# Cross-attention and MoE kernel: softmax denominators inverted over 64 partitions, and side jobs, low-part splits and statistics rescheduled inside each attention group

A Trainium2 kernel in raw Bass, reviewed for correctness before it was run.

## The reference

~~~python
import numpy as np
import jax
import jax.numpy as jnp
def _softmax(x, axis=-1):
    return jax.nn.softmax(x, axis=axis)
def _gelu(x):
    return jax.nn.gelu(x, approximate=True)
def _silu(x):
    return jax.nn.silu(x)
def _sigmoid(x):
    return jax.nn.sigmoid(x)
def _layernorm(x, axis=-1, eps=1e-05):
    m = jnp.mean(x, axis=axis, keepdims=True)
    v = jnp.var(x, axis=axis, keepdims=True)
    return (x - m) / jnp.sqrt(v + eps)
def _scatter_add(tgt, idx, src, axis=0):
    return tgt.at[idx].add(src)
def _segment_sum(src, seg, n):
    return jax.ops.segment_sum(src, seg, n)
kernel_name = 'mk_xattn_ffn_d1_seqx_r8_5ba744'
def setup_inputs(seed: int=0):
    np.random.seed(seed)
    _w = jnp.asarray
    def _rec_inputs():
        import jax
        import jax.numpy as jnp
        _rk = jax.random.key(seed)
        x = -7.109e-05 + 0.9999 * jax.random.normal(jax.random.fold_in(_rk, 1), (16, 256, 128), jnp.float32)
        _lenS = 256 - jax.random.randint(jax.random.fold_in(_rk, 7), (16,), 0, max(1, 256 // 4) + 1, jnp.int32)
        _lenS2 = 1601 - jax.random.randint(jax.random.fold_in(_rk, 8), (16,), 0, max(1, 1601 // 4) + 1, jnp.int32)
        _ctx_768P = jax.random.normal(jax.random.fold_in(_rk, 11), (16, 16, 96), jnp.float32)
        _ctx_768c = jax.random.dirichlet(jax.random.fold_in(_rk, 511), 0.3 * jnp.ones((16,), jnp.float32), (16, 1601))
        _ctx_768t = jnp.einsum('bsk,bkd->bsd', _ctx_768c, _ctx_768P)
        _ctx_768t = _ctx_768t * jax.lax.rsqrt(jnp.mean(jnp.square(_ctx_768t)) + 1e-12) * 0.953939
        ctx_768 = 0.000486113 + 1.00014 * (_ctx_768t + 0.3 * jax.random.normal(jax.random.fold_in(_rk, 611), (16, 1601, 96), jnp.float32))
        return (x, ctx_768)
    x, ctx_768 = _rec_inputs()
    def _L0_xattn_setup():
        import jax, jax.numpy as jnp
        import numpy as np
        HEADS = 16
        DIM_HEAD = 64
        SCALE = DIM_HEAD ** (-0.5)
        key = jax.random.key(seed)
        ks = jax.random.split(key, 7)
        B, Nq, Dq = (16, 512, 128)
        Nc, Dc = (77, 96)
        inner = HEADS * DIM_HEAD
        return {'x': jax.random.normal(ks[0], (B, Nq, Dq), jnp.float32), 'context': jax.random.normal(ks[1], (B, Nc, Dc), jnp.float32), 'Wq': jax.random.normal(ks[2], (Dq, inner), jnp.float32) * Dq ** (-0.5), 'Wk': jax.random.normal(ks[3], (Dc, inner), jnp.float32) * Dc ** (-0.5), 'Wv': jax.random.normal(ks[4], (Dc, inner), jnp.float32) * Dc ** (-0.5), 'Wo': jax.random.normal(ks[5], (inner, Dq), jnp.float32) * inner ** (-0.5), 'bo': jnp.zeros((Dq,), jnp.float32)}
    _L0_xattn_all = _L0_xattn_setup()
    _L0_xattn_in = {k: v for k, v in _L0_xattn_all.items() if k in ('Wq', 'Wk', 'Wv', 'Wo', 'bo')}
    del _L0_xattn_all
    def _L0_ffn_setup():
        import jax, jax.numpy as jnp
        import numpy as np
        from jax import lax
        B, S, H = (2, 128, 128)
        I = 64
        E = 32
        TOP_K = 4
        N_GROUP = 4
        TOPK_GROUP = 2
        SCALE = 2.5
        N_SHARED = 2
        SH_I = I * N_SHARED
        def _route(tokens, router_weight, router_bias):
            logits = tokens.astype(jnp.float32) @ router_weight.astype(jnp.float32).T
            scores = jax.nn.sigmoid(logits)
            sfc = scores + router_bias[None, :]
            T = tokens.shape[0]
            grp = sfc.reshape(T, N_GROUP, E // N_GROUP)
            group_scores = lax.top_k(grp, 2)[0].sum(-1)
            _, gidx = lax.top_k(group_scores, TOPK_GROUP)
            gmask = jax.nn.one_hot(gidx, N_GROUP, dtype=sfc.dtype).sum(1)
            smask = jnp.broadcast_to(gmask[:, :, None], (T, N_GROUP, E // N_GROUP)).reshape(T, E)
            tmp = jnp.where(smask > 0, sfc, 0.0)
            _, topk_idx = lax.top_k(tmp, TOP_K)
            topk_w = jnp.take_along_axis(scores, topk_idx, axis=1)
            topk_w = topk_w / (topk_w.sum(-1, keepdims=True) + 1e-20)
            topk_w = topk_w * SCALE
            return (topk_idx, topk_w)
        key = jax.random.key(seed)
        ks = jax.random.split(key, 10)
        std = 0.02
        return {'hidden_states': jax.random.normal(ks[0], (B, S, H), jnp.float32), 'router_weight': jax.random.normal(ks[1], (E, H), jnp.float32) * std, 'router_bias': jnp.zeros((E,), jnp.float32), 'gate_w': jax.random.normal(ks[2], (E, I, H), jnp.float32) * std, 'up_w': jax.random.normal(ks[3], (E, I, H), jnp.float32) * std, 'down_w': jax.random.normal(ks[4], (E, H, I), jnp.float32) * std, 'shared_gate_w': jax.random.normal(ks[5], (SH_I, H), jnp.float32) * std, 'shared_up_w': jax.random.normal(ks[6], (SH_I, H), jnp.float32) * std, 'shared_down_w': jax.random.normal(ks[7], (H, SH_I), jnp.float32) * std}
    _L0_ffn_all = _L0_ffn_setup()
    _L0_ffn_in = {k: v for k, v in _L0_ffn_all.items() if k in ('router_weight', 'router_bias', 'gate_w', 'up_w', 'down_w', 'shared_gate_w', 'shared_up_w', 'shared_down_w')}
    del _L0_ffn_all
    return {'x': x, 'ctx_768': ctx_768, 'L0_xattn_Wq': _L0_xattn_in['Wq'], 'L0_xattn_Wk': _L0_xattn_in['Wk'], 'L0_xattn_Wv': _L0_xattn_in['Wv'], 'L0_xattn_Wo': _L0_xattn_in['Wo'], 'L0_xattn_bo': _L0_xattn_in['bo'], 'L0_ffn_router_weight': _L0_ffn_in['router_weight'], 'L0_ffn_router_bias': _L0_ffn_in['router_bias'], 'L0_ffn_gate_w': _L0_ffn_in['gate_w'], 'L0_ffn_up_w': _L0_ffn_in['up_w'], 'L0_ffn_down_w': _L0_ffn_in['down_w'], 'L0_ffn_shared_gate_w': _L0_ffn_in['shared_gate_w'], 'L0_ffn_shared_up_w': _L0_ffn_in['shared_up_w'], 'L0_ffn_shared_down_w': _L0_ffn_in['shared_down_w']}
def reference(x, ctx_768, L0_xattn_Wq, L0_xattn_Wk, L0_xattn_Wv, L0_xattn_Wo, L0_xattn_bo, L0_ffn_router_weight, L0_ffn_router_bias, L0_ffn_gate_w, L0_ffn_up_w, L0_ffn_down_w, L0_ffn_shared_gate_w, L0_ffn_shared_up_w, L0_ffn_shared_down_w):
    import jax
    import jax.numpy as jnp
    def _L0_xattn_ref(x, context, Wq, Wk, Wv, Wo, bo):
        import jax, jax.numpy as jnp
        import numpy as np
        HEADS = 16
        DIM_HEAD = 64
        SCALE = DIM_HEAD ** (-0.5)
        B, Nq, _ = x.shape
        Nc = context.shape[1]
        q = (x @ Wq).reshape(B, Nq, HEADS, DIM_HEAD).transpose(0, 2, 1, 3)
        k = (context @ Wk).reshape(B, Nc, HEADS, DIM_HEAD).transpose(0, 2, 1, 3)
        v = (context @ Wv).reshape(B, Nc, HEADS, DIM_HEAD).transpose(0, 2, 1, 3)
        sim = jnp.einsum('bhid,bhjd->bhij', q, k) * SCALE
        attn = jax.nn.softmax(sim, axis=-1)
        out = jnp.einsum('bhij,bhjd->bhid', attn, v)
        out = out.transpose(0, 2, 1, 3).reshape(B, Nq, HEADS * DIM_HEAD)
        return out @ Wo + bo
    def _L0_ffn_ref(hidden_states, router_weight, router_bias, gate_w, up_w, down_w, shared_gate_w, shared_up_w, shared_down_w):
        import jax, jax.numpy as jnp
        import numpy as np
        from jax import lax
        B, S, H = (2, 128, 128)
        I = 64
        E = 32
        TOP_K = 4
        N_GROUP = 4
        TOPK_GROUP = 2
        SCALE = 2.5
        N_SHARED = 2
        SH_I = I * N_SHARED
        def _route(tokens, router_weight, router_bias):
            logits = tokens.astype(jnp.float32) @ router_weight.astype(jnp.float32).T
            scores = jax.nn.sigmoid(logits)
            sfc = scores + router_bias[None, :]
            T = tokens.shape[0]
            grp = sfc.reshape(T, N_GROUP, E // N_GROUP)
            group_scores = lax.top_k(grp, 2)[0].sum(-1)
            _, gidx = lax.top_k(group_scores, TOPK_GROUP)
            gmask = jax.nn.one_hot(gidx, N_GROUP, dtype=sfc.dtype).sum(1)
            smask = jnp.broadcast_to(gmask[:, :, None], (T, N_GROUP, E // N_GROUP)).reshape(T, E)
            tmp = jnp.where(smask > 0, sfc, 0.0)
            _, topk_idx = lax.top_k(tmp, TOP_K)
            topk_w = jnp.take_along_axis(scores, topk_idx, axis=1)
            topk_w = topk_w / (topk_w.sum(-1, keepdims=True) + 1e-20)
            topk_w = topk_w * SCALE
            return (topk_idx, topk_w)
        tokens = hidden_states.reshape(-1, H)
        topk_idx, topk_w = _route(tokens, router_weight, router_bias)
        gate_vals = jax.nn.silu(jnp.einsum('th,eih->tei', tokens, gate_w))
        up_vals = jnp.einsum('th,eih->tei', tokens, up_w)
        hidden_vals = gate_vals * up_vals
        expert_out = jnp.einsum('tei,ehi->teh', hidden_vals, down_w)
        sel = jnp.take_along_axis(expert_out, topk_idx[:, :, None], axis=1)
        mixed = (sel * topk_w[:, :, None].astype(sel.dtype)).sum(1)
        mixed = mixed.reshape(hidden_states.shape)
        sg = jax.nn.silu(jnp.einsum('bsh,ih->bsi', hidden_states, shared_gate_w))
        su = jnp.einsum('bsh,ih->bsi', hidden_states, shared_up_w)
        shared = jnp.einsum('bsi,hi->bsh', sg * su, shared_down_w)
        return mixed + shared
    x = x + _L0_xattn_ref(_layernorm(x, axis=-1), ctx_768, L0_xattn_Wq, L0_xattn_Wk, L0_xattn_Wv, L0_xattn_Wo, L0_xattn_bo)
    x = x + _L0_ffn_ref(_layernorm(x, axis=-1), L0_ffn_router_weight, L0_ffn_router_bias, L0_ffn_gate_w, L0_ffn_up_w, L0_ffn_down_w, L0_ffn_shared_gate_w, L0_ffn_shared_up_w, L0_ffn_shared_down_w)
    return x
_drawn_inputs = setup_inputs
def setup_inputs(seed=0):
    import zlib
    import numpy as np
    out = dict(_drawn_inputs(seed))
    spreads = {'L0_xattn_bo': (0.0, 0.1), 'L0_ffn_router_bias': (0.0, 0.8)}
    factors = {'L0_ffn_router_weight': 8.0,
     'L0_ffn_gate_w': 8.0,
     'L0_ffn_up_w': 8.0,
     'L0_ffn_down_w': 8.0,
     'L0_ffn_shared_gate_w': 8.0,
     'L0_ffn_shared_up_w': 8.0,
     'L0_ffn_shared_down_w': 8.0}
    for name, (base, spread) in spreads.items():
        noise = np.random.default_rng([zlib.crc32(name.encode()), seed]).standard_normal(out[name].shape)
        drawn = base * np.exp(spread * noise) if base else spread * noise
        out[name] = jnp.asarray(drawn.astype(out[name].dtype))
    for name, factor in factors.items():
        out[name] = (out[name] * factor).astype(out[name].dtype)
    return out
~~~

## The kernel before

This version passed the check below.

Parts that the change does not touch are left out, as marked.

~~~python
from contextlib import ExitStack
import concourse.bass as bass
from concourse import mybir
ALU = mybir.AluOpType
ACT = mybir.ActivationFunctionType
AX = mybir.AxisListType
F32 = mybir.dt.float32
F32R = mybir.dt.float32r
P = 128
BANK = 512
TOP_K, N_EGROUP, TOPK_EGROUP, ROUTE_SCALE = 4, 4, 2, 2.5
EPS = 1e-5
BIG = 1e30
def xattn_moe(nc, x, ctx_keys, ctx_turned, last_keys, attn_w, bo, router_wT, router_b, moe_w, w_rows, r_rows, out):
    T, D = x.shape[1], x.shape[2]
    B, DC, KEYS = ctx_turned.shape
    NC = KEYS - 1
    NQ = T * P // B
    DH, H = 64, 16
    E = router_wT.shape[1]
    NP = moe_w.shape[1]
    SCALE = float(DH) ** -0.5
    assert D == P and NQ == 2 * P and E == 32 and NP == E // 2 + 1
    GH = 4
    GQ = GH * NQ
    NGB = H // GH
    NG = B * NGB
    FULL = NC // P
    TAIL = NC - FULL * P
    S = FULL + 1
    MAXW = NC // 4
    NT = GQ // P
    NM = 4 * NT
    NCH = T // 4
    OW = DC + 1
    assert TAIL == P // 2 and NC % 4 == 0
    stack = ExitStack()
    with stack:
        def sb(where, name, shape, dt=F32):
            return where.enter_context(nc.sbuf_tensor(name, shape, dt))
        def sem(name):
            return stack.enter_context(nc.semaphore(name))
        x1 = sb(stack, "x1", [P, T + 4, D])
        ident = sb(stack, "ident", [P, P])
        x2T = sb(stack, "x2T", [P, B * NQ])
        w_new = sb(stack, "w_new", [P, 2 * E])
        w_turned = sb(stack, "w_turned", [P, 2, 2 * E])
        w_rep = [sb(stack, "w_rep0", [P, 4, BANK])]
        B_hi = sb(stack, "B_hi", [P, NGB, 3, P], F32R)
        with ExitStack() as whole:
            B_raw = sb(whole, "B_raw", [P, NGB, 3, P])
        B_lo = sb(stack, "B_lo", [P, NGB, 3, P], F32R)
        oT = sb(stack, "oT", [OW, GQ])
        r_rep = sb(stack, "r_rep", [DC, GQ])
        o_hi = sb(stack, "o_hi", [P, 3, NQ], F32R)
        with ExitStack() as whole:
            o_all = sb(whole, "o_all", [P, 3, NQ])
        o_lo = sb(stack, "o_lo", [P, 3, NQ], F32R)
        y_sum = sb(stack, "y_sum", [P, NQ])
        den = sb(stack, "den", [NT, P])
        rwT = sb(stack, "rwT", [P, E])
        rb_rows = sb(stack, "rb_rows", [P, E])
        earlier = sb(stack, "earlier", [P, N_EGROUP, N_EGROUP])
        power = sb(stack, "power", [P, 4])
        stats = sb(stack, "stats", [P, 4, 6])
        moments = sb(stack, "moments", [P, 4, 2])
        var_eps = sb(stack, "var_eps", [P, 4])
        rstd = sb(stack, "rstd", [P, 4])
        xn = sb(stack, "xn", [P, 4, D])
        x2f = sb(stack, "x2f", [P, 2 * P])
        e_row = sb(stack, "e_row", [NT, 2, P])
        last_T = sb(stack, "last_T", [OW, B])
        B_sum = sb(stack, "B_sum", [OW, D])
        B_rest = sb(stack, "B_rest", [DC, D])
        spare = sb(stack, "spare", [P, 1])
        pool_spare = sb(stack, "pool_spare", [P, 1])
        ex = sb(stack, "ex", [P, 2, E])
        ra = sb(stack, "ra", [P, 2, E])
        sigmoid = sb(stack, "sigmoid", [P, 2, E])
        choice = sb(stack, "choice", [P, 2, E + TOP_K])
        struck = sb(stack, "struck", [P, 2, E + TOP_K])
        top8 = sb(stack, "top8", [P, 2 * N_EGROUP, 8])
        best8 = sb(stack, "best8", [P, 2, 8])
# ... lines 84 to 96 left out
        for half in range(2):
            cT_hi.append(sb(att, f"cT_hi{half}", [OW, NC + TAIL], F32R))
            cT_lo.append(sb(att, f"cT_lo{half}", [DC, FULL * P], F32R))
            v_hi.append(sb(att, f"v_hi{half}", [P, S, OW], F32R))
            v_lo.append(sb(att, f"v_lo{half}", [P, S, OW], F32R))
            qT_hi.append(sb(att, f"qT_hi{half}", [OW, GQ], F32R))
            qT_lo.append(sb(att, f"qT_lo{half}", [DC, GQ], F32R))
        m_part = sb(att, "m_part", [P, NT, 5])
        m_neg = sb(att, "m_neg", [P, NT])
        m_row = sb(att, "m_row", [NT, P], F32R)
        neg_last = sb(att, "neg_last", [DC, 1])
        with ExitStack() as early:
            aw = sb(early, "aw", [P, H // 2, 448])
            A_raw = sb(early, "A_raw", [P, NGB, 3, P])
        p_full = sb(att, "p_full", [P, 2, GQ])
        p_hi = sb(att, "p_hi", [P, 4, GQ], F32R)
        p_lo = sb(att, "p_lo", [P, 3, GQ], F32R)
        s_half = sb(att, "s_half", [TAIL, GQ])
        att.close()
        moe = stack.enter_context(ExitStack())
# ... lines 117 to 129 left out
        st = stack.enter_context(nc.psum_tensor("st", [P, 2, 2, BANK], F32))
        op = stack.enter_context(nc.psum_tensor("op", [P, 2, BANK], F32))
        side = stack.enter_context(nc.psum_tensor("side", [P, 2, BANK], F32))
# ... lines 133 to 169 left out
        s_sum = sem("half_tile_scores_summed")
        s_el = sem("last_key_exponentials_kept")
        s_dl = sem("denominators_landed")
        s_rd = sem("inverted_denominators_stored")
        s_rr = sem("spread_denominators_landed")
        s_on = sem("output_divided")
# ... lines 176 to 183 left out
        s_lo_pool = sem("probabilities_lo_kept_by_pool")
        s_pv = sem("output_accumulated")
        s_oe = sem("output_kept")
        s_rc = sem("denominators_inverted")
        s_wh = sem("moe_weights_hi_kept")
        s_wl = sem("moe_weights_lo_kept")
        s_wd = sem("turned_routing_weights_stored")
        s_wb = [sem(f"spread_routing_weights_{part}_landed") for part in range(4)]
        s_xxh = sem("x2_hi_kept")
        s_xxl = sem("x2_lo_kept")
        s_ga = sem("gate_made")
        s_up = sem("up_and_weights_made")
        s_si = sem("gate_activated")
        s_gm = sem("gate_times_up_made")
        s_hd = sem("hidden_made")
        s_hh = sem("hidden_hi_kept")
        s_hl = sem("hidden_lo_kept")
        s_dn = sem("hidden_projected")
        s_yk = sem("turned_output_kept")
        s_yt = sem("output_turned_back")
        s_fin = sem("chunk_finished")
        s_out = sem("chunk_stored")
        both = lambda t: t.rearrange("p a b -> p (a b)")
        PLACES = {2: ("MM", "M"), 3: ("MM", "M"), 4: ("MM", "MM"), 5: ("MM", "M"), 6: ("MM", "M"),
                  7: ("MM", "MM"), 8: ("MM", "MM"), 9: ("MM", "MM"), 10: ("MM", "MM"), 11: ("", "T"),
                  12: ("Z", "Q", "Q")}
        EXTRA = {1: {3: "V", 5: "U"}, 2: {5: "L", 3: "N"}, 3: {5: "R"}}
        KINDS = "MULNRZVTQ"
        JOBS0 = 6
        J0_X, J0_Q, J0_Q1, J0_T = 0, 1, 3, 5
        def places(g):
            i = g % NGB
            drop = {0: "Z", 1: "V", NG - 2: "LQ", NG - 1: "MTQ"}.get(g, "")
            at = {t: (ab[0], ab[1] + EXTRA.get(i, {}).get(t, ""), *ab[2:]) for t, ab in PLACES.items()}
            return {t: tuple("".join(o for o in part if o not in drop) for part in ab) for t, ab in at.items()}
        order = ["".join("".join(parts) for parts in places(g).values()) for g in range(NG)]
        first_job = [JOBS0 + sum(len(o) for o in order[:g]) for g in range(NG + 1)]
        JOBS_END = first_job[NG]
        def jobs_at(g):
            return {kind: [first_job[g] + j for j, o in enumerate(order[g]) if o == kind] for kind in KINDS}
        def turns(body):
            for b in range(B):
                for i in range(NGB):
                    body(b, i, b * NGB + i)
        def bank(j):
            return side[:, j % 2, :]
        HALF = 6
        def tile_of(s):
            return s if s < HALF else FULL if s == HALF else s - 1
        def step_of(tile):
            return tile if tile < HALF else tile + 1
        def rows(s):
            return TAIL if s == HALF else P
        DT = DC // 3
        def stacked(tile, n, banks):
            return [(tile[:, n, 0:2, 0:DC], banks[:, :, 0:DC]),
                    (tile[:, n, 2, 0:DC], banks[:, 0, DC:2 * DC]),
                    (tile[:, n, :, DC:P], banks[:, 1, DC:2 * DC].rearrange("p (k m) -> p k m", k=3))]
        def unstacked(tile, where, k):
            last = slice(3 * NQ, GQ)
            if k == 0:
                return [(tile[0:DC, 0:BANK], where[0:DC, :]),
                        (tile[0:DT, last], where[DC:P, 0:NQ]),
                        (tile[DT:2 * DT, last], where[DC:P, NQ:BANK])]
            return [(tile[0:DC, BANK:3 * NQ], where[0:DC, 0:NQ]),
                    (tile[2 * DT:DC, last], where[DC:P, 0:NQ])]
        POOL_STEPS = (3, 5, 7, 9, 11)
        DVE_STEPS = tuple(s for s in range(S) if s not in POOL_STEPS)
        def slot(s):
            return 3 if s == HALF else tile_of(s) % 3
        def wait_rest(eng, g, s):
            if s < 0:
                g, s = g - 1, s + S
            if g >= 0:
                mine, done = (POOL_STEPS, s_lo_pool) if s in POOL_STEPS else (DVE_STEPS, s_lo)
                eng.wait_ge(done, g * len(mine) + mine.index(s) + 1)
        PIECES = (slice(0, 3), slice(3, 6), slice(6, 9), slice(9, 13))
        def hslot(g):
            return g % 4
        block = stack.enter_context(nc.Block())
        @block.sync
        def _(sp):
            sp.dma_start(x1[:, 2:4, :], x[:, 0:2, :]).then_inc(s_x, 16)
            sp.dma_start(aw[:, 0:2, :], attn_w[:, 0:2, :]).then_inc(s_w[0], 16)
            sp.dma_start(keys_tur[:, :], ctx_turned[0]).then_inc(s_tur, 16)
            sp.dma_start(aw[:, 2:4, :], attn_w[:, 2:4, :]).then_inc(s_w[1], 16)
            sp.dma_start(keys_nat[:, :, :], ctx_keys[0]).then_inc(s_nat, 16)
            sp.dma_start(aw[:, 4:8, :], attn_w[:, 4:8, :]).then_inc(s_w[2], 16)
            sp.wait_ge(s_const, 1)
            sp.dma_start(B_sum[DC:OW, :], bo).then_inc(s_bo, 16)
            sp.dma_start(last_T[:, :], last_keys).then_inc(s_bo, 16)
            sp.dma_start(x1[:, 4:T + 2, :], x[:, 2:T, :]).then_inc(s_xr, 16)
            sp.dma_start(rwT[:, :], router_wT).then_inc(s_rl, 16)
            sp.dma_start(rb_rows[:, :], router_b.to_broadcast([P, E])).then_inc(s_rl, 16)
            def load_context(batch, pieces_split):
                sp.wait_ge(s_v, pieces_split)
                sp.dma_start(keys_tur[:, :], ctx_turned[batch]).then_inc(s_tur, 16)
                sp.dma_start(keys_nat[:, :, :], ctx_keys[batch]).then_inc(s_nat, 16)
            def send_max_row(used, slot):
                sp.wait_ge(s_drain, used)
                sp.dma_start(qT_hi[slot][DC:OW, :].bitcast(F32).rearrange("o (a b) -> o a b", b=P),
                             m_row[:, :].bitcast(F32)).then_inc(s_ml, 16)
            def send_denominators(g):
                sp.wait_ge(s_oe, g + 1)
                sp.dma_start(den[:, :], oT[DC:OW, :].rearrange("o (a b) -> o a b", b=P)).then_inc(s_dl, 16)
            def spread_inverted(g):
                sp.wait_ge(s_rc, 2 * g + 2)
                sp.dma_start(r_rows[g % 2].rearrange("(a b) -> a b", b=P), den[:, :]).then_inc(s_rd, 16)
                sp.wait_ge(s_rd, 16 * (g + 1))
                sp.wait_ge(s_on, g)
                sp.dma_start(r_rep[:, :], r_rows[g % 2:g % 2 + 1, :].to_broadcast([DC, GQ])).then_inc(s_rr, 16)
            load_context(1, NGB)
            send_max_row(J0_T + 1, 0)
            def load_moe_weights(part, lo, hi):
                sp.dma_start(gud_raw[:, lo:hi, :, :], moe_w[:, lo:hi, :, :]).then_inc(s_mw[part], 16)
            def store_routing(batch):
                sp.wait_ge(s_rw, batch + 1)
                c, first = batch // 2, batch % 2 * 2 * P
                for run in range(4):
                    rows = w_rows[c, :, first:first + 2 * P].rearrange("e (t r j) -> e t r j", t=2, r=4)
                    sp.dma_start(rows[:, :, run, :],
                                 w_turned[run * E:(run + 1) * E, batch % 2, :].rearrange("e (t j) -> e t j", t=2)).then_inc(s_wd, 16)
            def spread_routing(c, part):
                if part == 0:
                    sp.wait_ge(s_wd, 128 * (c + 1))
                for half in range(2):
                    rows = w_rows[c, 8 * part + half:8 * part + 8:2, :].rearrange("(o e) t -> o e t", o=1)
                    sp.dma_start(w_rep[part][half * DH:(half + 1) * DH, :, :],
                                 rows.to_broadcast([DH, 4, BANK])).then_inc(s_wb[part], 16)
            def body(b, i, g):
                if g:
# ... lines 315 to 354 left out
        def _(pool):
# ... lines 356 to 374 left out
            for half in range(2):
                link(pool.memset(cT_hi[half][DC:OW, 0:NC].bitcast(F32), 1.0))
                link(pool.memset(cT_hi[half][DC:OW, NC:].bitcast(F32), 0.0))
            for half in range(2):
                pool.memset(v_hi[half][:, :, DC:OW].bitcast(F32), 1.0)
                pool.memset(v_lo[half][:, :, DC:OW].bitcast(F32), 0.0)
            pool.memset(sigmoid[:, :, :], 0.0)
            pool.memset(g_sum[:, :, :], 0.0)
# ... lines 383 to 417 left out
                if i == 0:
                    pool.wait_ge(s_nat, 16 * (b + 2))
                    pool.wait_ge(s_tur, 16 * (b + 2))
                shift(slice(i * MAXW, (i + 1) * MAXW), PIECES[i]).then_inc(s_ss, 1)
            def piece_hi(b, i, g):
                other, cols = (b + 1) % 2, slice(i * MAXW, (i + 1) * MAXW)
                pool.wait_ge(s_ss, g + 2)
                if i == 0 and g:
                    pool.wait_ge(s_oe, g)
                pool.tensor_copy(cT_hi[other][0:DC, cols], keys_tur[:, cols])
                pool.tensor_copy(v_hi[other][:, PIECES[i], 0:DC], keys_nat[:, PIECES[i], :]).then_inc(s_sh, 1)
            def piece_lo(b, i, g):
                pool.wait_ge(s_sh, g + 2)
                split_lo((b + 1) % 2, slice(i * MAXW, (i + 1) * MAXW), PIECES[i]).then_inc(s_v, 1)
            def x2_rest(c):
                pool.wait_ge(s_xxh, c + 1)
                pool.tensor_tensor(x2_lo[:, c % 2, :], x2T[:, c * BANK:(c + 1) * BANK],
                                   x2_hi[:, c % 2, :].bitcast(F32), ALU.subtract).then_inc(s_xxl, 1)
            def body(b, i, g):
                for s in POOL_STEPS:
                    pool.wait_ge(s_ex, g * S + s + 1)
                    pool.tensor_tensor(p_lo[:, slot(s), :], p_full[:, (g * S + s) % 2, :],
                                       p_hi[:, slot(s), :].bitcast(F32), ALU.subtract).then_inc(s_lo_pool, 1)
                    if s == 11 and i == 1:
                        deviations(b + 2, slice(0, 4))
                    if s == 9 and g == 0:
                        pool.tensor_copy(B_hi[:, :, :, :], B_raw[:, :, :, :]).then_inc(s_Bh, 1)
                    if s == 9 and g == 1:
                        pool.wait_ge(s_bs, 1)
                        pool.wait_ge(s_Bh, 1)
                        pool.tensor_tensor(B_lo[:, :, :, :], B_raw[:, :, :, :], B_hi[:, :, :, :].bitcast(F32),
                                           ALU.subtract).then_inc(s_Bl, 1)
                    if b < B - 1 and s < 9:
                        {3: piece_shifted, 5: piece_hi, 7: piece_lo}[s](b, i, g)
                    elif g == NG - 1 and s == 7:
                        x2_rest(0)
            turns(body)
            for c in range(NCH):
                for q in range(NP):
                    g = c * NP + q
                    pool.wait_ge(s_hh, g + 1)
                    pool.tensor_tensor(h_lo[:, hslot(g), :], hid[:, hslot(g), :], h_hi[:, hslot(g), :].bitcast(F32),
                                       ALU.subtract).then_inc(s_hl, 1)
                    if c == 1 and q == 10:
                        deviations(B + 2, slice(2, 4))
                    if q == 9 and c + 1 < NCH:
                        x2_rest(c + 1)
        @block.tensor
        def _(pe):
# ... lines 467 to 495 left out
            def max_scores(where, k, slot, par):
                tile, part = k % (NT), k // (NT)
                return pe.matmul(where[:, 0:MAXW], qT_hi[slot][0:DC, tile * P:(tile + 1) * P],
                                 cT_hi[par][0:DC, part * MAXW:(part + 1) * MAXW], start=True, stop=True)
            def turn_maxima(where):
                pe.transpose(where[0:NT, 0:P], m_neg[:, :], ident[:, :]).then_inc(s_fill, 1)
            def taken_off(where, batch):
                pe.matmul(where[:, 0:D], last_T[:, batch:batch + 1].to_broadcast([OW, P]), B_sum[:, :],
                          start=True, stop=True).then_inc(s_fill, 1)
            turn_tokens(bank(J0_X), 1, 0)
# ... lines 506 to 514 left out
            for k in range(0, NM, 2):
# ... lines 516 to 521 left out
                for j in range(2):
                    tile, part = u % (NT), u // (NT) * 2 + j
                    mm = pe.matmul(where[:, j, 0:MAXW], qT_hi[0][0:DC, tile * P:(tile + 1) * P],
                                   cT_hi[0][0:DC, part * MAXW:(part + 1) * MAXW], start=True, stop=True)
# ... lines 526 to 560 left out
            def weigh(s, par):
                tile = tile_of(s)
                halves = [slice(j * BANK, (j + 1) * BANK) for j in range(2)]
                for j in range(2):
                    pe.matmul(op[0:OW, j, :], v_hi[par][:, tile, :], p_hi[:, slot(s), halves[j]],
                              start=(s == 0), stop=False)
                for j in range(2):
                    pe.matmul(op[0:OW, j, :], v_hi[par][:, tile, :], p_lo[:, slot(s), halves[j]],
                              start=False, stop=False)
                for j in range(2):
                    mm = pe.matmul(op[0:OW, j, :], v_lo[par][:, tile, :], p_hi[:, slot(s), halves[j]],
                                   start=False, stop=(s == S - 1))
                mm.then_inc(s_pv, 1)
            def weigh_half(par):
                halves = [slice(j * BANK, (j + 1) * BANK) for j in range(2)]
                for j in range(2):
                    pe.matmul(op[0:OW, j, :], v_hi[par][:, FULL, :], p_hi[:, slot(HALF), halves[j]],
                              start=False, stop=False)
                for j in range(2):
                    mm = pe.matmul(op[0:OW, j, :], v_lo[par][:, FULL, :], p_hi[:, slot(HALF), halves[j]],
                                   start=False, stop=False)
                mm.then_inc(s_pv, 1)
# ... lines 583 to 596 left out
            def body(b, i, g):
# ... lines 598 to 600 left out
                made = dict.fromkeys(KINDS, 0)
                def side_jobs(kinds):
                    for kind in kinds:
                        k = made[kind]
# ... lines 605 to 608 left out
                        if kind == "M":
                            if k == 0:
                                pe.wait_ge(s_qh, 2 * g + 4)
                            if i == NGB - 1 and k in (0, 3 * NT):
                                pe.wait_ge(s_sh, g + (1 if k == 0 else 2))
                            max_scores(where, k, (i + 1) % 2, next_par).then_inc(s_fill, 1)
# ... lines 615 to 641 left out
                def pv(s):
# ... lines 643 to 647 left out
                    else:
                        weigh(s, par)
                at = places(g)
                for t in range(2, S):
                    qk(t)
                    side_jobs(at[t][0])
                    pv(t - 2)
                    side_jobs(at[t][1])
                pv(S - 2)
                if g == NG - 1:
                    pv(S - 1)
                    return
                side_jobs(at[S - 1][2])
                pe.wait_ge(s_ml, 16 * (g + 2))
                pe.wait_ge(s_ex, n + (S - 1))
# ... lines 663 to 738 left out
        def _(act):
            def tokens_hi(where, half, count):
                act.wait_ge(s_fill, count)
                act.activation(x_hi[:, half, :], where[:, 0:NQ], ACT.Copy).then_inc(s_xh, 1)
            def keep_x2(where, at):
                act.activation(x2T[:, at], where[:, 0:NQ], ACT.Copy).then_inc(s_x2, 1)
            def keep_exponentials(where, filled):
                act.wait_ge(s_fill, filled)
# ... lines 747 to 785 left out
            def keep_last(group, kept):
                act.wait_ge(s_drain, kept)
                if group >= 2:
                    act.wait_ge(s_rc, 2 * (group - 1))
                act.activation(e_row[:, group % 2, :], m_row[:, :].bitcast(F32), ACT.Exp, scale=SCALE).then_inc(s_el, 1)
            def keep_output(steps):
                act.wait_ge(s_pv, steps)
                act.wait_ge(s_on, steps // S - 1)
                act.activation(oT[:, :], both(op[0:OW]), ACT.Copy).then_inc(s_oe, 1)
            def divided_hi(g, projected):
                act.wait_ge(s_on, g + 1)
# ... lines 797 to 899 left out
        def _(dve):
# ... lines 901 to 911 left out
            def last_stats(tiles, first):
# ... lines 913 to 916 left out
                which = slice(first, first + len(tiles))
                dve.tensor_scalar(var_eps[:, which], moments[:, which, 1], EPS, None, ALU.add).then_inc(s_var, 1)
            def normalise(tiles, first, count):
                dve.wait_ge(s_rstd, count)
                for q, tile in enumerate(tiles, first):
                    ins = dve.tensor_scalar(xn[:, q, :], x1[:, tile, :], moments[:, q, 0:1], rstd[:, q:q + 1],
                                            ALU.subtract, ALU.mult)
                ins.then_inc(s_xn, 1)
            def tokens_lo(where, half, count):
                dve.wait_ge(s_xh, count)
                dve.tensor_tensor(x_lo[:, half, :], where[:, 0:NQ], x_hi[:, half, :].bitcast(F32),
                                  ALU.subtract).then_inc(s_drain, 1)
            def keep_x2f(where, count):
                dve.wait_ge(s_x2, count)
                dve.tensor_copy(x2f[:, :], where[:, 0:NQ]).then_inc(s_drain, 1)
            def queries_lo(where, count, k, slot):
                dve.wait_ge(s_qh, count)
                high = unstacked(qT_hi[slot], where, k)
                for (into, made), (kept, _) in zip(unstacked(qT_lo[slot], where, k), high):
                    ins = dve.tensor_tensor(into, made, kept.bitcast(F32), ALU.subtract)
                ins.then_inc(s_drain, 1)
            def combine_max():
                dve.tensor_reduce(m_neg[:, :], m_part[:, :, :], AX.X,
                                  ALU.max, negate=True).then_inc(s_mc, 1)
            def keep_max_rows(where, filled):
                dve.wait_ge(s_fill, filled)
                dve.tensor_copy(m_row[:, :], where[0:NT, 0:P]).then_inc(s_drain, 1)
            def invert_denominators(g):
                dve.wait_ge(s_dl, 16 * (g + 1))
                dve.wait_ge(s_el, g + 1)
                dve.tensor_tensor(den[:, :], den[:, :], e_row[:, g % 2, :], ALU.add).then_inc(s_rc, 1)
                dve.wait_ge(s_rc, 2 * g + 1)
                dve.reciprocal(den[:, :], den[:, :]).then_inc(s_rc, 1)
            def divide_first(g):
                dve.wait_ge(s_rr, 16 * (g + 1))
                dve.tensor_tensor(o_all[0:DC, :, :].rearrange("p k t -> p (k t)"), oT[0:DC, 0:3 * NQ],
                                  r_rep[:, 0:3 * NQ], ALU.mult)
            def divide_last(g):
                for k in range(3):
                    third = slice(k * DT, (k + 1) * DT)
                    ins = dve.tensor_tensor(o_all[DC:P, k, :], oT[third, 3 * NQ:GQ], r_rep[third, 3 * NQ:GQ], ALU.mult)
                ins.then_inc(s_on, 1)
            def divided_lo(g):
                dve.wait_ge(s_oh, g + 1)
                dve.tensor_tensor(o_lo[:, :, :], o_all[:, :, :], o_hi[:, :, :].bitcast(F32),
                                  ALU.subtract).then_inc(s_ol, 1)
            def add_outputs(where, filled, g):
                dve.wait_ge(s_fill, filled)
                if g % NGB:
                    dve.tensor_tensor(y_sum[:, :], where[:, 0:NQ], y_sum[:, :], ALU.add).then_inc(s_drain, 1)
                else:
                    dve.tensor_copy(y_sum[:, :], where[:, 0:NQ]).then_inc(s_drain, 1)
            def add_batch(where, filled, tiles):
                dve.wait_ge(s_fill, filled)
                dve.tensor_tensor(x1[:, tiles, :], where[:, 0:NQ].rearrange("p (t d) -> p t d", t=2),
                                  x1[:, tiles, :], ALU.add).then_inc(s_drain, 1)
            def add_taken_off(where, filled, tiles):
                dve.wait_ge(s_fill, filled)
                plus = where[:, 0:D].rearrange("p (t d) -> p t d", t=1).to_broadcast([P, 2, D])
                dve.tensor_tensor(x1[:, tiles, :], plus, x1[:, tiles, :], ALU.add).then_inc(s_drain, 1)
            one = lambda t: t.rearrange("p t (g a) -> p t g a", a=1)
            square = [P, 2, N_EGROUP, N_EGROUP]
# ... lines 979 to 981 left out
            def route_sigmoid():
                link(dve.tensor_scalar(ra[:, :, :], ex[:, :, :], 1.0, None, ALU.add))
                link(dve.reciprocal(sigmoid[:, :, :], ra[:, :, :]))
                bias = rb_rows[:, :].rearrange("p (a b) -> p a b", a=1).to_broadcast([P, 2, E])
                link(dve.tensor_tensor(choice[:, :, 0:E], sigmoid[:, :, :], bias, ALU.add))
            def route_scores():
                carry()
# ... lines 989 to 993 left out
                flat = g_sum[:, :, :].rearrange("p t g -> p (t g)")
                link(dve.tensor_tensor(flat, top8[:, :, 0], top8[:, :, 1], ALU.add))
            def route_groups():
                mine = one(g_sum[:, :, :]).to_broadcast(square)
# ... lines 998 to 1001 left out
                link(dve.tensor_tensor(g_same[:, :, :, :], g_same[:, :, :, :], before, ALU.mult))
                link(dve.tensor_tensor(g_more[:, :, :, :], g_more[:, :, :, :], g_same[:, :, :, :], ALU.add))
                link(dve.tensor_reduce(g_keep[:, :, :], g_more[:, :, :, :], AX.X, ALU.add))
                link(dve.tensor_scalar(g_keep[:, :, :], g_keep[:, :, :], TOPK_EGROUP - 0.5, None, ALU.is_lt))
                kept = choice[:, :, 0:E].rearrange("p t (g e) -> p t g e", g=N_EGROUP)
# ... lines 1007 to 1020 left out
            def route_weights(batch):
                link(dve.tensor_tensor(ra[:, :, :], struck[:, :, 0:E], choice[:, :, 0:E], ALU.not_equal))
                link(dve.tensor_tensor(ra[:, :, :], sigmoid[:, :, :], ra[:, :, :], ALU.mult))
                link(dve.tensor_reduce(r1[:, :], ra[:, :, :], AX.X, ALU.add))
                link(dve.tensor_scalar(r1[:, :], r1[:, :], 1e-20, None, ALU.add))
                link(dve.reciprocal(r1[:, :], r1[:, :]))
                share = r1[:, :].rearrange("p (a b) -> p a b", b=1).to_broadcast([P, 2, E])
                link(dve.scalar_tensor_tensor(w_new[:, :].rearrange("p (t e) -> p t e", t=2), ra[:, :, :], ROUTE_SCALE,
# ... lines 1029 to 1045 left out
            for u in range(NM // 2):
                where = (st[:, 0], st[:, 1], op)[u % 3]
                tile, part = u % (NT), u // (NT) * 2
                if u == NM // 2 - 2:
                    for k in range(2):
                        queries_lo(bank(J0_Q1 + k), k + 3, k, 1)
                dve.wait_ge(s_mx, u + 1)
                dve.tensor_reduce(m_part[:, tile, part:part + 2], where[:, :, 0:MAXW], AX.X,
                                  ALU.max).then_inc(s_mxd, 1)
            dve.wait_ge(s_mxd, NM // 2)
# ... lines 1056 to 1064 left out
            def body(b, i, g):
# ... lines 1066 to 1075 left out
                def sum_half():
                    dve.wait_ge(s_low, g + 1)
                    dve.tensor_tensor(s_half[:, :], both(st[0:TAIL, (n + HALF) % 2]), s_half[:, :],
                                      ALU.add).then_inc(s_sum, 1)
                def side_jobs(kinds):
                    for kind in kinds:
                        k = made[kind]
# ... lines 1083 to 1085 left out
                        if kind == "M":
                            dve.wait_ge(s_fill, filled)
                            dve.tensor_reduce(m_part[:, k % NT, k // NT:k // NT + 1], where[:, 0:MAXW], AX.X, ALU.max).then_inc(s_drain, 1)
                            if k == NM - 1:
                                dve.wait_ge(s_drain, filled)
# ... lines 1091 to 1103 left out
                        elif kind == "T":
                            dve.wait_ge(s_ml, 16 * (g + 1))
                            dve.wait_ge(s_el, g + 1)
                            keep_max_rows(where, filled)
                        else:
                            queries_lo(where, 2 * g + 4 + k + 1, k, i % 2)
                def batch_stats():
                    if place["V"]:
                        dve.wait_ge(s_drain, place["V"][0] + 1)
                    first_stats(tiles[2:], 2)
                    last_stats(tiles, 0)
                def early_steps():
                    if i == 0:
                        first_stats(tiles[:2], 0)
                    elif i == 1:
                        normalise(tiles, 0, b + 2)
                    elif i == 2:
                        strike()
                    else:
                        route_sigmoid()
                def late_steps(group):
                    if group % NGB == 1:
                        route_groups()
                    elif group % NGB == 2:
                        route_weights(group // NGB - 2)
                    elif group % NGB == 3:
                        route_scores()
                tiles = [2 * b + q for q in (4, 5, 0, 1)]
                at = places(g)
                lo(0)
                for t in range(2, S):
                    if t == S - 1:
                        side_jobs(at[t][0])
                        lo(t - 1)
                        lo(t)
                    elif t == HALF:
                        side_jobs(at[t][0])
                        lo(t - 1)
                        sum_half()
                    elif t == S - 2:
                        lo(t - 1)
                        if g:
                            divided_lo(g - 1)
                        side_jobs(at[t][0])
                    elif t == S - 3 and g:
                        side_jobs(at[t][0])
                        divide_first(g - 1)
                        divide_last(g - 1)
                    else:
                        side_jobs(at[t][0])
                        lo(t - 1)
                    side_jobs(at[t][1])
                    if g and t == 4:
                        invert_denominators(g - 1)
                    if i == 1 and t == S - 2:
                        batch_stats()
                    elif g and t == S - 2:
                        late_steps(g - 1)
                    if g == NG - 1:
                        for q in (2 * t - 4, 2 * t - 3):
                            if q < NP:
                                weights_lo(q)
                side_jobs(at[S - 1][2])
                early_steps()
                if g == NG - 1:
                    late_steps(g)
                if g == 0:
                    link(dve.tensor_reduce(B_sum[0:DC, :], B_raw[0:DC, :, :, :].rearrange("p i k d -> p d (i k)"), AX.X,
                                           ALU.add))
                    for k in range(3):
                        ins = dve.tensor_reduce(B_rest[k * DT:(k + 1) * DT, :],
                                                B_raw[DC:P, :, k, :].rearrange("p i d -> p d i"), AX.X, ALU.add)
                    link(ins)
                    dve.tensor_tensor(B_sum[0:DC, :], B_sum[0:DC, :], B_rest[:, :], ALU.add).then_inc(s_bs, 1)
            turns(body)
            def add_output(c):
                dve.wait_ge(s_yt, c + 1)
                tiles = slice(c * 4 + 2, c * 4 + 6)
                dve.tensor_tensor(x1[:, tiles, :], op[:, 1, :].rearrange("p (a b) -> p a b", b=P),
                                  x1[:, tiles, :], ALU.add).then_inc(s_fin, 1)
            for c in range(NCH):
                for q in range(NP):
# ... lines 1186 to 1241 left out
def kernel(**inputs):
# ... lines 1243 to 1272 left out
    args = [nc.dram_tensor("in_" + name, a.shape, F32, kind="ExternalInput").ap() for name, a in laid.items()]
    out = nc.dram_tensor("out_x", (P, 32, P), F32, kind="ExternalOutput").ap()
    w_rows = nc.dram_tensor("w_rows", (8, 32, 512), F32, kind="Internal").ap()
    r_rows = nc.dram_tensor("r_rows", (2, 1024), F32, kind="Internal").ap()
    xattn_moe(nc, *args, w_rows, r_rows, out)
    r = run_bass_kernel_spmd(nc, [{"in_" + name: a for name, a in laid.items()}], core_ids=[0])
    return np.ascontiguousarray(r.results[0]["out_x"].transpose(1, 0, 2)).reshape(16, 256, P)
~~~

## The change

The change shortens the Vector engine's serial work in each attention group. The 1024 denominators and the last key's exponentials are laid out by DMA as `[64, 2, 16]`, so one short reduce and one short reciprocal replace two 128-wide operations on 8 partitions. GpSimd takes the low part of step 12 instead of step 11. The output projection, the query projections and the batch statistics move to the end of the group, so that the last probability splits are not held up behind them.

~~~diff
--- before.py
+++ after.py
@@ -56,9 +56,10 @@
         with ExitStack() as whole:
             o_all = sb(whole, "o_all", [P, 3, NQ])
         o_lo = sb(stack, "o_lo", [P, 3, NQ], F32R)
         y_sum = sb(stack, "y_sum", [P, NQ])
-        den = sb(stack, "den", [NT, P])
+        den = sb(stack, "den", [GQ // 16, 2, 16])
+        inverse = sb(stack, "inverse", [GQ // 16, 16])
         rwT = sb(stack, "rwT", [P, E])
         rb_rows = sb(stack, "rb_rows", [P, E])
         earlier = sb(stack, "earlier", [P, N_EGROUP, N_EGROUP])
         power = sb(stack, "power", [P, 4])
@@ -203,11 +204,11 @@
         s_yt = sem("output_turned_back")
         s_fin = sem("chunk_finished")
         s_out = sem("chunk_stored")
         both = lambda t: t.rearrange("p a b -> p (a b)")
-        PLACES = {2: ("MM", "M"), 3: ("MM", "M"), 4: ("MM", "MM"), 5: ("MM", "M"), 6: ("MM", "M"),
-                  7: ("MM", "MM"), 8: ("MM", "MM"), 9: ("MM", "MM"), 10: ("MM", "MM"), 11: ("", "T"),
-                  12: ("Z", "Q", "Q")}
+        PLACES = {2: ("MM", "MM"), 3: ("MM", "M"), 4: ("MM", "MM"), 5: ("MM", "M"), 6: ("MM", "M"),
+                  7: ("MM", "MM"), 8: ("MM", "MM"), 9: ("MM", "MM"), 10: ("MM", "M"), 11: ("", "T"),
+                  12: ("", "", "ZQQ")}
         EXTRA = {1: {3: "V", 5: "U"}, 2: {5: "L", 3: "N"}, 3: {5: "R"}}
         KINDS = "MULNRZVTQ"
         JOBS0 = 6
         J0_X, J0_Q, J0_Q1, J0_T = 0, 1, 3, 5
@@ -246,9 +247,9 @@
                         (tile[0:DT, last], where[DC:P, 0:NQ]),
                         (tile[DT:2 * DT, last], where[DC:P, NQ:BANK])]
             return [(tile[0:DC, BANK:3 * NQ], where[0:DC, 0:NQ]),
                     (tile[2 * DT:DC, last], where[DC:P, 0:NQ])]
-        POOL_STEPS = (3, 5, 7, 9, 11)
+        POOL_STEPS = (3, 5, 7, 9, 12)
         DVE_STEPS = tuple(s for s in range(S) if s not in POOL_STEPS)
         def slot(s):
             return 3 if s == HALF else tile_of(s) % 3
         def wait_rest(eng, g, s):
@@ -283,13 +284,15 @@
                 sp.wait_ge(s_drain, used)
                 sp.dma_start(qT_hi[slot][DC:OW, :].bitcast(F32).rearrange("o (a b) -> o a b", b=P),
                              m_row[:, :].bitcast(F32)).then_inc(s_ml, 16)
             def send_denominators(g):
+                sp.wait_ge(s_el, g + 1)
+                sp.dma_start(den[:, 1, :], e_row[:, g % 2, :].rearrange("a (c d) -> a c d", d=16)).then_inc(s_dl, 16)
                 sp.wait_ge(s_oe, g + 1)
-                sp.dma_start(den[:, :], oT[DC:OW, :].rearrange("o (a b) -> o a b", b=P)).then_inc(s_dl, 16)
+                sp.dma_start(den[:, 0, :], oT[DC:OW, :].rearrange("o (a b) -> o a b", b=16)).then_inc(s_dl, 16)
             def spread_inverted(g):
                 sp.wait_ge(s_rc, 2 * g + 2)
-                sp.dma_start(r_rows[g % 2].rearrange("(a b) -> a b", b=P), den[:, :]).then_inc(s_rd, 16)
+                sp.dma_start(r_rows[g % 2].rearrange("(a b) -> a b", b=16), inverse[:, :]).then_inc(s_rd, 16)
                 sp.wait_ge(s_rd, 16 * (g + 1))
                 sp.wait_ge(s_on, g)
                 sp.dma_start(r_rep[:, :], r_rows[g % 2:g % 2 + 1, :].to_broadcast([DC, GQ])).then_inc(s_rr, 16)
             load_context(1, NGB)
@@ -437,9 +440,9 @@
                 for s in POOL_STEPS:
                     pool.wait_ge(s_ex, g * S + s + 1)
                     pool.tensor_tensor(p_lo[:, slot(s), :], p_full[:, (g * S + s) % 2, :],
                                        p_hi[:, slot(s), :].bitcast(F32), ALU.subtract).then_inc(s_lo_pool, 1)
-                    if s == 11 and i == 1:
+                    if s == 12 and i == 1:
                         deviations(b + 2, slice(0, 4))
                     if s == 9 and g == 0:
                         pool.tensor_copy(B_hi[:, :, :, :], B_raw[:, :, :, :]).then_inc(s_Bh, 1)
                     if s == 9 and g == 1:
@@ -941,13 +944,12 @@
             def keep_max_rows(where, filled):
                 dve.wait_ge(s_fill, filled)
                 dve.tensor_copy(m_row[:, :], where[0:NT, 0:P]).then_inc(s_drain, 1)
             def invert_denominators(g):
-                dve.wait_ge(s_dl, 16 * (g + 1))
-                dve.wait_ge(s_el, g + 1)
-                dve.tensor_tensor(den[:, :], den[:, :], e_row[:, g % 2, :], ALU.add).then_inc(s_rc, 1)
+                dve.wait_ge(s_dl, 32 * (g + 1))
+                dve.tensor_reduce(inverse[:, :], den[:, :, :].rearrange("p t q -> p q t"), AX.X, ALU.add).then_inc(s_rc, 1)
                 dve.wait_ge(s_rc, 2 * g + 1)
-                dve.reciprocal(den[:, :], den[:, :]).then_inc(s_rc, 1)
+                dve.reciprocal(inverse[:, :], inverse[:, :]).then_inc(s_rc, 1)
             def divide_first(g):
                 dve.wait_ge(s_rr, 16 * (g + 1))
                 dve.tensor_tensor(o_all[0:DC, :, :].rearrange("p k t -> p (k t)"), oT[0:DC, 0:3 * NQ],
                                   r_rep[:, 0:3 * NQ], ALU.mult)
@@ -1132,11 +1134,15 @@
                 at = places(g)
                 lo(0)
                 for t in range(2, S):
                     if t == S - 1:
-                        side_jobs(at[t][0])
                         lo(t - 1)
                         lo(t)
+                        if i == 1:
+                            batch_stats()
+                        elif g:
+                            late_steps(g - 1)
+                        side_jobs(at[t][0])
                     elif t == HALF:
                         side_jobs(at[t][0])
                         lo(t - 1)
                         sum_half()
@@ -1154,12 +1160,8 @@
                         lo(t - 1)
                     side_jobs(at[t][1])
                     if g and t == 4:
                         invert_denominators(g - 1)
-                    if i == 1 and t == S - 2:
-                        batch_stats()
-                    elif g and t == S - 2:
-                        late_steps(g - 1)
                     if g == NG - 1:
                         for q in (2 * t - 4, 2 * t - 3):
                             if q < NP:
                                 weights_lo(q)
~~~

## The check

The check is the build for the chip, then a run in the instruction-level simulator with its race detector on. The run must end, and the outputs must be finite and agree with the reference within bounds. The ways it can end:

A. it passes
B. a data race: two accesses to the same memory (SBUF, PSUM or DRAM) that nothing orders, a PSUM bank conflict among them
C. a semaphore race: a wait that different increments can meet, or an increment or clear that is not ordered with a wait and can change what the wait sees
D. deadlock or hang: instructions wait on each other for ever, whether the build finds the cycle, the simulator stops, or the run times out
E. NaN or inf turns up in an output or on the way
F. wrong values: finite, but they differ from the reference by more than the check allows
G. a read of memory that was never written or still holds another tile's data, or an access out of bounds
H. the build refuses the kernel: no space, an operand or instruction that the hardware rules do not allow, or a check of the builder such as low-precision accumulation
I. the chip stops the program with an error

## The review, before the run

**Denominator path.**
- `den[:, 1, :]` takes `e_row` as `a (c d)`. Query q = 128a + 16c + d lands in row q//16, column q%16, and `oT` split with `b=16` gives the same layout. `r_rows` is written with `b=16` from `inverse`. The layouts agree.
- The `e_row` source is `[8, 8, 16]` and the destination is `[64, 16]`. Each side takes its partitions from dim 0 and both hold 1024 elements. The old code already paired `[1, 8, 128]` with `[8, 128]`. A small build risk remains.
- `s_dl` gets 16 + 16 per group and the visible wait is `32 * (g + 1)`, the full sum. Group g+1's DMAs should follow `spread_inverted(g)`, which waits `s_rc` 2g+2. An early increment then cannot meet the wait.
- Reuse of `e_row` is held by `act.wait_ge(s_rc, 2 * (group - 1))`. DVE raises that only after both DMAs of group-2 have landed.
- `inverse` is rewritten only after `s_rd` of the previous group, through SP and `s_dl`. The reduce and the reciprocal are separated by `s_rc` 2g+1. Safe.

**POOL_STEPS.**
- GpSimd still does five steps per group and DVE eight. `wait_rest` derives its counts from the tuples.
- Step 12 uses slot 2, last used by step 9. ACT should already have waited for that slot's accumulation before writing `p_hi`, and GpSimd follows through `s_ex`. Step 11 on DVE uses slot 1, last used by step 8, with the same protection.
- `lo(11)` now comes before the statistics, so `pv(11)` is not held up.
- `deviations` at step 12 meets `batch_stats` at t = 12, and `normalise` comes later. There is no cycle.

**M jobs.** The new counts are 4+3+4+3+3+4+4+4+3 = 32 = NM. Job k = 24 moves to t = 8. Its `s_sh` wait is met by `piece_hi` after GpSimd step 5. The last M is still before T.

**The Z, Q, Q tail is the least trustworthy place.** Z projects the previous group's output, so `places` drops it only at g = 0. At g = NG-1 = 63 the drop string is `"MTQ"`, so Z stays. The old entry put it at `at[12][0]`, and PE ran it inside the t loop. The new entry `12: ("", "", "ZQQ")` puts it at `at[12][2]`.

PE's body was not edited. After the loop it runs `pv(S - 2)`, then `if g == NG - 1: pv(S - 1); return`, and only after that `side_jobs(at[S - 1][2])`. In group 63 PE therefore returns without issuing Z. The early return was harmless before, because the third part held only a Q, and Q is dropped there.

DVE has no such return. It calls `side_jobs(at[S - 1][2])` for every g, so it enters `add_outputs` for group 62's output and waits on `s_fill`.

With i = 3, `order[63]` is "RZ": R is job JOBS_END-2 and Z is job JOBS_END-1. PE's fills stop at JOBS_END-1 and DVE waits for JOBS_END. PE's next natural fill is the projection of group 63. It needs `s_on`, `s_oh` and `s_ol` for that group, and DVE makes `s_on` and `s_ol` only after leaving this body. DVE waits for PE and PE waits for DVE.

PE's code after the loop is not shown. If some independent fill came first, it would satisfy the Z wait by count, but every later count would still be one short. The last job's wait could then never be met. Both routes end in a hang.

**Groups 0 to 62.** PE, with no early return, and DVE both reach Z, Q, Q in the same order. Q still follows `qk(12)`, so `qT` is not overwritten while it is being read. DVE drains Z before Q1 needs its bank. No earlier failure was found.

**Space and numerics.** `den` and `inverse` together use fewer bytes per partition than before. The fp32 sum and reciprocal are the same arithmetic.

Chances: A 4%, B 3%, C 2%, D 84%, E 0.5%, F 1.5%, G 1%, H 3.5%, I 0.5%.

Forecast: D

## The result

The version deadlocked.

~~~text
DeadlockException: Deadlock detected!
simulate(): machine quiescent with 43 timeline(s) still parked — deadlock:
  core 0 I-20195: parked on DeviceAcquire { device: Engine { engine: PE, component: WAIT_STAGE }, role: OTHER, parts: DeviceParts { mask: 65535, mode: 0 } }
  core 0 I-20195: parked on SemWait { wait: SyncWait { sync_type: semaphore, id: 173, ant_name: Some("hidden_made"), wait_mode: sem_ge_imm, wait_value: Some(1), wait_reg: None }, receive_overhead_ns: 29 }
  core 0 I-20196: parked on DeviceAcquire { device: Engine { engine: PE, component: WAIT_STAGE }, role: OTHER, parts: DeviceParts { mask: 65535, mode: 0 } }
  core 0 I-20197: parked on DeviceAcquire { device: Engine { engine: PE, component: WAIT_STAGE }, role: OTHER, parts: DeviceParts { mask: 65535, mode: 0 } }
  core 0 I-20199: parked on DeviceAcquire { device: Engine { engine: PE, component: WAIT_STAGE }, role: OTHER, parts: DeviceParts { mask: 65535, mode: 0 } }
  core 0 I-2289: parked on SemWait { wait: SyncWait { sync_type: semaphore, id: 174, ant_name: Some("hidden_hi_kept"), wait_mode: sem_ge_imm, wait_value: Some(1), wait_reg: None }, receive_overhead_ns: 35 }
  core 0 I-2291: parked on DeviceAcquire { device: Engine { engine: Pool, component: WAIT_STAGE }, role: OTHER, parts: DeviceParts { mask: 65535, mode: 0 } }
  core 0 I-2293: parked on DeviceAcquire { device: Engine { engine: Pool, component: WAIT_STAGE }, role: OTHER, parts: DeviceParts { mask: 65535, mode: 0 } }
  core 0 I-2295: parked on DeviceAcquire { device: Engine { engine: Pool, component: WAIT_STAGE }, role: OTHER, parts: DeviceParts { mask: 65535, mode: 0 } }
  core 0 I-2297: parked on DeviceAcquire { device: Engine { engine: Pool, component: WAIT_STAGE }, role: OTHER, parts: DeviceParts { mask: 65535, mode: 0 } }
  core 0 I-2299: parked on DeviceAcquire { device: Engine { engine: Pool, component: WAIT_STAGE }, role: OTHER, parts: DeviceParts { mask: 65535, mode: 0 } }
  core 0 I-2301: parked on DeviceAcquire { device: Engine { engine: Pool, component: WAIT_STAGE }, role: OTHER, parts: DeviceParts { mask: 65535, mode: 0 } }
  core 0 I-2303: parked on DeviceAcquire { device: Engine { engine: Pool, component: WAIT_STAGE }, role: OTHER, parts: DeviceParts { mask: 65535, mode: 0 } }
  core 0 I-2305: parked on DeviceAcquire { device: Engine { engine: Pool, component: WAIT_STAGE }, role: OTHER, parts: DeviceParts { mask: 65535, mode: 0 } }
  core 0 I-2313: parked on DeviceAcquire { device: Engine { engine: Pool, component: ISSUE_QUEUE }, role: OTH
~~~

## The repair

A later version passed the same check. Against the failing version:

~~~diff
--- before.py
+++ after.py
@@ -651,22 +651,22 @@
                     else:
                         weigh(s, par)
                 at = places(g)
                 for t in range(2, S):
                     qk(t)
                     side_jobs(at[t][0])
                     pv(t - 2)
                     side_jobs(at[t][1])
                 pv(S - 2)
+                side_jobs(at[S - 1][2])
                 if g == NG - 1:
                     pv(S - 1)
                     return
-                side_jobs(at[S - 1][2])
                 pe.wait_ge(s_ml, 16 * (g + 2))
                 pe.wait_ge(s_ex, n + (S - 1))
                 if i == NGB - 1:
                     pe.wait_ge(s_v, NGB * (b + 2))
                 scores(n + S, 0, (i + 1) % 2, next_par)
                 pe.wait_ge(s_ex, n + S)
                 scores(n + S, 1, (i + 1) % 2, next_par)
                 pv(S - 1)
             pe.wait_ge(s_v, NGB)
~~~

## Which parts matter

Each of these was run through the same check:

- only the part of the repair at lines 660 to 660 (from `if g == NG - 1:`) of the failing version: was refused by the build ("IndexError: list index out of range /   line 680, in _: turns(body) /   line 228, in turns: body(b, i, b * NGB + i)")
- only the part of the repair at lines 663 to 663 (from `side_jobs(at[S - 1][2])`) of the failing version: deadlocked, as before

## Why

**The fault.** The change moved the Z job in `PLACES` from the first part of entry 12 to its third: `12: ("Z", "Q", "Q")` became `12: ("", "", "ZQQ")`. The PE body runs the third part after its loop, behind an early exit. It runs `pv(S - 2)`, then `if g == NG - 1:` with `pv(S - 1)` and `return`, and only below that `side_jobs(at[S - 1][2])`.

B = 16 and NGB = 4, so NG = 64 and the last group is 63. The drop string there is `"MTQ"`, which removes Q but leaves Z. Before the change the third part held one Q, so it was empty in group 63 and the return skipped nothing. After the change it holds Z.

**The arithmetic.** With i = 3, `order[63]` is "RZ", so Z is job `JOBS_END - 1`. PE returns without issuing it, and its `s_fill` increment does not exist. DVE's body has no return and calls `side_jobs(at[S - 1][2])` in every group, so it looks for that fill. That Z is the job served by `add_outputs` is inferred, because the branch is left out.

**Code order.**
- DVE, the waiter: the Z job at the end of its group-63 body, then `early_steps()`, `late_steps(g)`, and the MoE loop.
- PE, the engine that should have filled: the return in group 63, then code that is left out, where it waits for "hidden_made" at 1.

DVE waits for a fill that PE has passed over. PE then waits for hidden values, which by inference depend on DVE code after that wait.

**What the message shows.** GpSimd's I-2289 waits for "hidden_hi_kept" at 1. That is `pool.wait_ge(s_hh, g + 1)` with c = 0 and q = 0, since the value is 1 only there. GpSimd had therefore issued all 64 bodies, step 12 of group 63 among them, whose wait is `s_ex` at 63·13 + 13 = 832. All exponentials existed, and PE was already parked at a wait for hidden values, so no earlier group is stuck. The stall lies at or after the end of group 63.

**The repair.** It moves `side_jobs(at[S - 1][2])` above the `if`. In groups 0 to 62 PE's order is unchanged. In group 63 PE now issues Z between `pv(S - 2)` and `pv(S - 1)`. This is a cure: the missing projection is computed, and the version passed the check.

Both halves of the move are needed:
- Adding the upper call alone was refused with "IndexError: list index out of range". Groups before the last then take the third part twice. In group 0 that part is "QQ", and a second pass asks for a third Q.
- Deleting the lower call alone deadlocked, since PE then issues no third part in any group.

The `den` and `inverse` layout, `POOL_STEPS`, the moved M jobs and the moved `batch_stats` have nothing to do with the fault. The passing version keeps them all.

**Not settled.** The message is cut off and shows no DVE line. DVE may have stopped at Z itself. A later fill may instead have met Z's count and left every later count one short. The left-out closing code of PE decides between the two.

## On a chip

The chip would hang too: the increment is absent from PE's instruction stream, so no timing can supply it. This rests on the code and on the Trainium skill's page "Debugging Trainium Hangs", which lists unsatisfiable semaphore waits as a cause of kernel hangs.

## The review in hindsight

The review was right, and its deciding step was to read the new third part of entry 12 against both engine bodies in group 63. It saw that `"MTQ"` keeps Z, that PE returns above `side_jobs(at[S - 1][2])`, and that DVE has no such return. It also explained why the old table hid the early exit.

One detail was put too firmly. "PE's next natural fill is the projection of group 63. It needs `s_on`, `s_oh` and `s_ol` for that group" describes code that is left out. The message shows PE parked at "hidden_made", and the printed code does not tell whether that wait comes before or after the projection. The review's next paragraph allowed for other fills coming first and reached the same letter, so the forecast did not depend on that step.

## What to carry to other kernels

When a shared schedule table drives several engines, moving an entry between slots can change what code outside the diff does. Find every place where each engine consumes that slot, and look for early returns and last-trip branches between them. Then write out the slot's contents for the first and last trips after all drop rules. An exit that skips an empty slot can become a missing semaphore increment once the slot is filled.
